# A change to a kernel

A Trainium2 kernel in raw Bass. Each change is traced through the code before it is run; then its result is given, and at the end why.

## The inputs

The reference program's inputs, by name, type and shape:

~~~text
L0_attn_a_x: float32 [8, 512, 128]
L0_attn_a_w_qkv: float32 [384, 128]
L0_attn_a_b_qkv: float32 [384]
L0_attn_a_w_out: float32 [128, 128]
L0_attn_a_b_out: float32 [128]
L0_attn_b_Wq: float32 [128, 128]
L0_attn_b_Wk: float32 [128, 128]
L0_attn_b_Wv: float32 [128, 128]
L0_attn_b_Wo: float32 [128, 128]
L0_ffn_w_gate: int32 [384, 128]
L0_ffn_w_up: int32 [384, 128]
L0_ffn_w_down: int32 [128, 384]
~~~

## The kernel

This version passes the check below. Parts that the changes do not touch are left out, as marked.

~~~python
import math
from contextlib import ExitStack
import concourse.bass as bass
from concourse import mybir
ALU = mybir.AluOpType
ACT = mybir.ActivationFunctionType
F32 = mybir.dt.float32
BF16 = mybir.dt.bfloat16
I32 = mybir.dt.int32
AX_X = mybir.AxisListType.X
P = 128
EPS = 1e-5
NEG = -1e30
QSCALE = 8.0 ** -0.5
CLIP = 1e-8
LOG_CLIP = math.log(CLIP)
DMA = 16
def hybrid_block(nc, x, w_qkv, b_qkv, w_out, b_out, wq_b, wk_b, wv_b, wo_b, w_gate, w_up, w_down, out):
    B, T, D = x.shape
    H, HD = 16, D // 16
    NT = T // P
    FC = w_gate.shape[0] // P
    RATIO = min(8, max(1, T // 64))
    L = T // RATIO
    GPT = P // RATIO
    HH = min(128, int(T * 0.1))
    NK = L + HH
    assert D == P and T == 512 and NK <= P
    Q_PART = (0, 0, 1, 1, 0, 2)
    K_PART = (0, 1, 0, 1, 2, 0)
    NPAIR = len(Q_PART)
    AL = 4
    A_SC = AL + NPAIR * HD
    A_MX = A_SC + 3
    B_SC = NPAIR * HD
    B_MX = B_SC + 3
    TILES = (((0, 0),), ((1, 0), (3, T - P)), ((2, 0),))
    WIDTH = (T, T, T - 2 * P)
    with ExitStack() as ctx:
        def sb(name, shape, dt=F32):
            return ctx.enter_context(nc.sbuf_tensor(name, shape, dt))
        def sem(name):
            return ctx.enter_context(nc.semaphore(name))
        bank = [ctx.enter_context(nc.psum_tensor(f"bank{i}", [P, 512], F32)) for i in range(8)]
        identf = sb("identf", [P, P])
        identb = sb("identb", [P, P], BF16)
        onesf = sb("onesf", [P, P])
# ... lines 48 to 78 left out
        XN = (2, 0, 1, 1)
# ... lines 80 to 119 left out
        NE = 8
        E = setup[:, :].rearrange("p (n t) -> p n t", n=NE)
# ... lines 122 to 125 left out
        Z = sb("Z", [P, H, NT])
# ... lines 127 to 129 left out
        rz = sb("rz", [P, H, NT])
# ... lines 131 to 134 left out
        psum = sb("psum", [P, T])
# ... lines 136 to 147 left out
        part_dram = [nc.dram_tensor(f"part_dram{s}", [B, P, 2, 3, T], BF16, kind="Internal").ap() for s in range(2)]
        x2_dram = nc.dram_tensor("x2_dram", [B, T, D], F32, kind="Internal").ap()
        nm_dram = [nc.dram_tensor(f"nm_dram{s}", [H, 3, T], BF16, kind="Internal").ap() for s in range(2)]
        kcp_dram = nc.dram_tensor("kcp_dram", [P, 3, NK], BF16, kind="Internal").ap()
# ... lines 152 to 189 left out
        s_s2 = [sem(f"scores_minus_max{s}") for s in range(2)]
        s_p = [sem(f"probabilities{s}") for s in range(2)]
        s_pv = [sem(f"heads_weighted{s}") for s in range(2)]
        s_rzo = [sem(f"sums_inverted{s}") for s in range(2)]
# ... lines 194 to 207 left out
        s_nnm = sem("norm_maxima")
        s_ew = sem("norm_exponentials")
        s_rzw = sem("norm_sums_inverted")
        s_wn = sem("token_weights")
        s_wt = sem("token_weights_transposed")
        s_wte = sem("token_weights_in_sbuf")
        s_kw = sem("weighted_tokens")
        s_wrep = sem("weights_repeated")
        s_sc = sem("probabilities_in_place")
        s_scv = sem("probabilities_in_place_by_vector_engine")
        s_ov = [sem(f"four_heads_out_of_psum{s}") for s in range(2)]
        s_tv = [sem(f"four_heads_transposed{s}") for s in range(2)]
        s_ic = sem("influence_columns_summed")
        s_cmp = sem("compressed_sums")
        s_den = sem("compressed_denominators")
        s_rden = sem("compressed_denominators_inverted")
        s_cat = sem("compressed_in_place")
        s_bs = sem("full_scores")
        s_bm = sem("full_maxima")
        s_be = sem("full_exponentials")
        s_bz = sem("full_log_sums")
        s_bt = sem("clip_thresholds")
        s_bn = sem("entropy_sums")
        s_brz = sem("full_sums_inverted")
        s_bi = sem("influences")
        s_imp = sem("importance_steps")
        s_dg = sem("importance_diagonals")
# ... lines 235 to 242 left out
        PT_AT = {0: 0, 1: T, 3: T + T - P, 2: 2 * T}
        def stack_rows(st_, j, base):
            return st_[base + j * HD:base + (j + 1) * HD, :, :]
        with nc.Block() as block:
# ... lines 247 to 312 left out
            def _(act):
                act.preload_act_table_set("natural_log_exp_and_others")
                for n, dst in enumerate((wqkvT[:, 0:P], wqkvT[:, P:2 * P], wqkvT[:, 2 * P:3 * P], woutT[:, :])):
                    act.wait_ge(s_wtr, n + 1)
                    act.activation(dst, bank[n][:, 0:P], ACT.Copy).then_inc(s_wev, 1)
                for i, w in enumerate((wgT, wuT, wdT)):
                    for c in range(FC):
                        n = 4 + i * FC + c
                        act.wait_ge(s_wtr, n + 1)
                        act.activation(w[:, c, :], bank[n % 8][:, 0:P], ACT.Copy).then_inc(s_wev, 1)
            @block.vector
            def _(dve):
                dve.wait_ge(s_const, 3)
                dve.tensor_copy(iota_f[:, :], iota_i[:, :]).then_inc(s_cdve, 1)
                dve.tensor_copy(alibi[:, 0:AL, :], alibi_i[:, :, :]).then_inc(s_cdve, 1)
                dve.wait_ge(s_w, 14 * DMA)
                dve.memset(bank[5][:, :], 0.0)
                dve.tensor_scalar(bqs[:, :], bqk[:, 0:1], QSCALE, None, ALU.mult).then_inc(s_cdve, 1)
                dve.tensor_scalar(wfp[:, :, :], wint[:, :, :], 1.0 / 127.0, None, ALU.mult).then_inc(s_wfp, 1)
            @block.tensor
            def _(pe):
# ... lines 334 to 345 left out
        RING = (bank[0], bank[1], bank[2], bank[6])
        RN = len(RING)
        QROWS = 32
        HPQ = P // QROWS
        INFL_LAG = 6
        NMAIN = NT * H
        LEAD = 1
        A1_PRE = H // 2
        S2_AT = A1_PRE
        A2_AT = S2_AT + 12
        A2_END = A2_AT + 29
        LEAVE_AT = (tuple(min(A2_AT + 3 * (3 * HPQ * (g + 1) + 2) // 5, A2_END) for g in range(H // HPQ)),
                    tuple(S2_AT + 3 * g + 2 for g in range(H // HPQ)))
        TURN_AT = ((32, 38, 45, 51), tuple(n + 3 for n in LEAVE_AT[1]))
        DIVIDE_AT = (tuple(n + 1 for n in TURN_AT[0]), tuple(n + 1 for n in TURN_AT[1]))
        S_TAIL = DIVIDE_AT[1][-1] + 1
        S_GATE_AT = (34, 36, 40)
        S_UP_AT = (43, 47, 50)
        S_DOWN_AT = 52
        A_TAIL = DIVIDE_AT[0][-1] + 1
        P_TAIL = A_TAIL + 8
        DVE_SCALES = 8
        M_TAIL = NMAIN + 2
        STEPS = NMAIN + 10
        def a2_tiles(n):
            return [u for u in range(3 * H) if A2_AT + (3 * u) // 5 == n]
        def s1_heads(h):
            return range(4 * (h - 4), 4 * (h - 4) + 4) if 4 <= h < 8 else ()
        def s2_heads(n):
            g, j = (n - S2_AT) // 3, (n - S2_AT) % 3
            return range(4 * g + 2 * j, 4 * g + 2 * j + 2) if 0 <= g < H // HPQ and j < 2 else ()
        CAUSAL = (((3, 0),), ((0, 0), (2, P)), ((1, 0),))
        def one_pass(i, a, p, m, s):
            with nc.Block() as block:
# ... lines 380 to 412 left out
                    def max_rows(s_, stk, base):
                        sp.wait_ge(s_mp[s_], 2)
                        sp.dma_start(nm_dram[s_], nmp[s_][:, :, :]).then_inc(s_nd[s_], DMA)
                        sp.wait_ge(s_nd[s_], DMA)
                        sp.dma_start(stk[base:base + 3, :, :], nm_dram[s_].rearrange("h r t -> r h t")
                                     ).then_inc(s_mrow[s_], DMA)
# ... lines 419 to 449 left out
                def _(pool):
                    def ln(u):
                        pool.wait_ge(s_mv[u], 1)
                        pool.tensor_tensor(ve[u][:, :], mv[u][:, :, 1], eps[:, :], ALU.add).then_inc(s_ve[u], 1)
                        pool.wait_ge(s_ve[u], 1)
                        pool.tensor_tensor(rstd[u][:, :], ve[u][:, :], neghalf[:, :], ALU.pow).then_inc(s_rs[u], 1)
                    def rest_of(k, c):
                        pool.wait_ge(s_hi[k], c + 1)
                        pool.tensor_tensor(rest[k][:, c, :], qf[k][:, c, :], part[k][:, c, 0, :], ALU.subtract
                                           ).then_inc(s_rest[k], 1)
                    def lows(k):
                        for c in range(2):
                            pool.wait_ge(s_hi[k], 3 + c)
                            pool.tensor_tensor(part[k][:, c, 2, :], rest[k][:, c, :], part[k][:, c, 1, :],
                                               ALU.subtract).then_inc(s_rest[k], 1)
                    def max_rest(k):
                        pool.wait_ge(s_ma[k], 2)
                        pool.tensor_tensor(nmr[k][:, :], nmf[k][:, :], nmp[k][:, 0, :], ALU.subtract
                                           ).then_inc(s_mp[k], 1)
                    def max_low(k):
                        pool.wait_ge(s_ma[k], 3)
                        pool.tensor_tensor(nmp[k][:, 2, :], nmr[k][:, :], nmp[k][:, 1, :], ALU.subtract
                                           ).then_inc(s_mp[k], 1)
                    def influence(n):
                        if n < DVE_SCALES:
                            pool.wait_ge(s_sc, n + 1)
                        else:
                            pool.wait_ge(s_scv, n - DVE_SCALES + 1)
                        pool.wait_ge(s_bi, n + 1)
                        pool.tensor_tensor(psum[:, :], psum[:, :], E[:, n % NE, :], ALU.add).then_inc(s_bi, 1)
                    if m:
                        pool.memset(psum[:, :], 0.0).then_inc(s_bi, 1)
                    if s:
                        pool.wait_ge(s_ka, 1)
                        pool.tensor_tensor(krest[:, :], kcat[:, :], kcp[:, 0, :], ALU.subtract).then_inc(s_kp, 1)
                        pool.wait_ge(s_ka, 2)
                        pool.tensor_tensor(kcp[:, 2, :], krest[:, :], kcp[:, 1, :], ALU.subtract).then_inc(s_kp, 1)
                    if m:
                        ln(2)
                        rest_of(1, 0)
                        rest_of(1, 1)
                        lows(1)
                        for c in range(2):
                            pool.wait_ge(s_vt[1], c + 1)
                            pool.tensor_tensor(kw[:, c, :, :], ktok[:, c, :, :], ktok[:, c, :, :], ALU.mult
                                               ).then_inc(s_sq, 1)
                    for n in range(STEPS):
                        if m and n < NMAIN:
                            h, t = n // NT, n % NT
                            pool.wait_ge(s_bz, n + 1)
                            pool.tensor_tensor(thr[:, h, t:t + 1], lnZ[:, h, t:t + 1], nmB[:, h, t:t + 1],
                                               ALU.subtract).then_inc(s_bt, 1)
                            if n >= INFL_LAG:
                                influence(n - INFL_LAG)
                        if s and n == 1:
                            max_rest(1)
                        if s and n == 2:
                            max_low(1)
                        if a and n == S2_AT + 1:
                            max_rest(0)
                        if a and n == S2_AT + 2:
                            max_low(0)
                        if s and n == S_TAIL + 4:
                            ln(3)
                        if a and n == A_TAIL + 4:
                            ln(1)
                        if p and n == A_TAIL + 5:
                            pool.wait_ge(s_xin, DMA)
                            if a:
                                pool.wait_ge(s_xr[1], 1)
                            for t in range(NT):
                                last = pool.tensor_tensor(xbo[:, t, :], xs[0][:, t, :], bo[:, :], ALU.add)
                            last.then_inc(s_xbo, 1)
                        if p and n == A_TAIL - 1:
                            ln(0)
                        if p and n == P_TAIL + 5:
                            rest_of(0, 0)
                        if p and n == P_TAIL + 7:
                            rest_of(0, 1)
                        if m and n == M_TAIL:
                            for k in range(NMAIN - INFL_LAG, NMAIN):
                                influence(k)
                        if p and n == P_TAIL + 8:
                            lows(0)
                @block.scalar
                def _(act):
                    def ln(u, ps):
                        act.wait_ge(s_xt[u], 1)
                        act.activation(xnT[XN[u]][:, :], ps[:, :], ACT.Copy).then_inc(s_xe[u], 1)
                    def qk(k, c, ps):
                        act.wait_ge(s_proj[k], c + 1)
                        if k == 0 and c == 0 and m:
                            act.wait_ge(s_rest[1], 4)
                        if k == 0:
                            act.activation(qf[k][:, c, :], ps[:, :], ACT.Identity,
                                           bias=bqk[:, 1:2] if c else bqs[:, 0:1],
                                           scale=1.0 if c else QSCALE).then_inc(s_qf[k], 1)
                        else:
                            act.activation(qf[k][:, c, :], ps[:, :], ACT.Copy, scale=1.0 if c else QSCALE
                                           ).then_inc(s_qf[k], 1)
                    def high(k, c):
                        act.wait_ge(s_qf[k], c + 1)
                        if k == 0 and c == 0 and m:
                            act.wait_ge(s_pd[1], DMA)
                        act.activation(part[k][:, c, 0, :], qf[k][:, c, :], ACT.Copy).then_inc(s_hi[k], 1)
                    def mid(k, c):
                        act.wait_ge(s_rest[k], c + 1)
                        act.activation(part[k][:, c, 1, :], rest[k][:, c, :], ACT.Copy).then_inc(s_hi[k], 1)
                    def max_high(k):
                        act.wait_ge(s_mt[k], 1)
                        act.activation(nmf[k][:, :], bank[5][0:H, :], ACT.Copy).then_inc(s_ma[k], 1)
                        act.wait_ge(s_ma[k], 1)
                        act.activation(nmp[k][:, 0, :], nmf[k][:, :], ACT.Copy).then_inc(s_ma[k], 1)
                    def max_mid(k):
                        act.wait_ge(s_mp[k], 1)
                        act.activation(nmp[k][:, 1, :], nmr[k][:, :], ACT.Copy).then_inc(s_ma[k], 1)
                    def leave(k, g):
                        act.wait_ge(s_pv[k], HPQ * (g + 1) * (1 if k else 3))
                        if g:
                            act.wait_ge(s_tv[k], g)
                        elif k == 0 and s:
                            act.wait_ge(s_tv[1], H // HPQ)
                        act.activation(ov[:, :], bank[5][:, :], ACT.Copy).then_inc(s_ov[k], 1)
                    def probabilities(n):
                        h, t = n // NT, n % NT
                        act.wait_ge(s_bn, n + 1)
                        act.wait_ge(s_brz, h + 1)
                        act.activation(E[:, n % NE, :], E[:, n % NE, :], ACT.Copy, scale=rz[:, h, t:t + 1]
                                       ).then_inc(s_sc, 1)
                    def out_t(k, ps):
                        act.wait_ge(s_ot[k], 1)
                        act.activation(oT[k][:, :], ps[:, :], ACT.Copy).then_inc(s_oe[k], 1)
                    def gate(k, c, ps):
                        act.wait_ge(s_g[k], c + 1)
                        act.activation(gated[:, k, c, :], ps[:, :], ACT.Copy).then_inc(s_gc[k], 1)
                    def silu(k):
                        act.wait_ge(s_gc[k], FC)
                        act.activation(gated[:, k, :, :], gated[:, k, :, :], ACT.Silu).then_inc(s_sil[k], 1)
                        act.preload_act_table_set("natural_log_exp_and_others")
# ... lines 589 to 611 left out
                    for n in range(STEPS):
# ... lines 613 to 634 left out
                                               ACT.Exp).then_inc(s_p[0], 1)
                        if m and n < NMAIN:
                            h, t = n // NT, n % NT
                            act.wait_ge(s_bm, n + 1)
                            if n >= NE:
                                act.wait_ge(s_bn, n - NE + 1)
                                act.wait_ge(s_bi, n - NE + 2)
                            act.activation(E[:, n % NE, :], RING[n % RN][:, :], ACT.Exp, bias=nmB[:, h, t:t + 1],
                                           accum_out=Z[:, h, t:t + 1]).then_inc(s_be, 1)
                            act.wait_ge(s_be, n + 1)
                            act.activation(lnZ[:, h, t:t + 1], Z[:, h, t:t + 1], ACT.Ln, scale=CLIP
                                           ).then_inc(s_bz, 1)
                            if INFL_LAG <= n < INFL_LAG + DVE_SCALES:
                                probabilities(n - INFL_LAG)
                        if m:
                            if n in (2, 4):
                                c = (n - 2) // 2
                                act.wait_ge(s_nnm, c + 1)
                                act.activation(ew[:, c, :], bank[7][0:H, :], ACT.Exp, bias=nnm[:, c:c + 1],
                                               accum_out=zw[:, c:c + 1]).then_inc(s_ew, 1)
                            if n in (4, 6):
                                c = (n - 4) // 2
                                act.wait_ge(s_ew, c + 1)
                                act.wait_ge(s_rzw, c + 1)
                                act.activation(ew[:, c, :], ew[:, c, :], ACT.Copy, scale=rzw[:, c:c + 1]
# ... lines 660 to 668 left out
                        if s:
                            if n in LEAVE_AT[1]:
                                leave(1, LEAVE_AT[1].index(n))
                            if n == S_TAIL + 1:
                                out_t(1, bank[7])
                            if n == S_TAIL + 7:
                                ln(3, bank[7])
                            if n - 1 in S_GATE_AT:
                                gate(1, S_GATE_AT.index(n - 1), bank[7])
                            if n == S_GATE_AT[-1] + 2:
                                silu(1)
# ... lines 680 to 705 left out
                def _(dve):
                    def stats(u):
                        for t in range(NT):
                            last = dve.bn_stats(st[u][:, t, :], (xs[0], xs[1], xs[2], xs[3])[u][:, t, :])
                        last.then_inc(s_st[u], 1)
                        dve.wait_ge(s_st[u], 1)
                        for t in range(NT):
                            last = dve.bn_aggr(mv[u][:, t, :], st[u][:, t, :])
                        last.then_inc(s_mv[u], 1)
                    def normalise(u):
                        dve.wait_ge(s_rs[u], 1)
                        if u == 0 and a:
                            dve.wait_ge(s_xt[1], 1)
                        if u == 3 and m:
                            dve.wait_ge(s_xt[2], 1)
                        for t in range(NT):
                            last = dve.tensor_scalar(xn[u // 2][:, t, :], xs[u][:, t, :], mv[u][:, t, 0:1],
                                                     rstd[u][:, t:t + 1], ALU.subtract, ALU.mult)
                        last.then_inc(s_xn[u], 1)
                    def causal_maxima(h):
                        for c, parts in enumerate(CAUSAL):
                            u = 3 * h + c
                            dve.wait_ge(s_s1[0], u + 1)
                            for t, at in parts:
                                last = dve.tensor_reduce(nm[0][:, t, h:h + 1],
                                                         bank[3 + u % 2][:, at:at + (t + 1) * P], AX_X, ALU.max,
                                                         negate=True)
                            last.then_inc(s_m1[0], 1)
                    def norm_four(k, g):
                        dve.wait_ge(s_tv[k], g + 1)
                        ps = bank[7][:, :].rearrange("p (t j e) -> p t j e", t=NT, j=HPQ)
                        dve.reciprocal(rzo[k][:, :, :], ps[:, :, :, HD]).then_inc(s_rzo[k], 1)
                        dve.wait_ge(s_rzo[k], g + 1)
                        dve.tensor_tensor(
                            o[k][:, :, g * HPQ * HD:(g + 1) * HPQ * HD].rearrange("p t (j d) -> p t j d", d=HD),
                            ps[:, :, :, 0:HD],
                            rzo[k][:, :, :].rearrange("p t (j a) -> p t j a", a=1).broadcast_to([P, NT, HPQ, HD]),
                            ALU.mult).then_inc(s_o[k], 1)
                    def residual(u, ps, written, before):
                        dve.wait_ge(written, 1)
                        dve.tensor_tensor(xs[u][:, :, :].rearrange("p t d -> p (t d)"), ps[:, :],
                                          before[:, :, :].rearrange("p t d -> p (t d)"), ALU.add
                                          ).then_inc(s_xr[u], 1)
                    def hidden(k, c, ps):
                        dve.wait_ge(s_g[k], FC + c + 1)
                        dve.wait_ge(s_sil[k], 1)
                        dve.tensor_tensor(gated[:, k, c, :], ps[:, :], gated[:, k, c, :], ALU.mult
                                          ).then_inc(s_hid[k], 1)
                    def entropy(n):
                        h, t = n // NT, n % NT
                        if n:
                            dve.wait_ge(s_bn, n)
                        dve.wait_ge(s_bt, n + 1)
                        dve.scalar_tensor_tensor(out=junk[:, :], in0=RING[n % RN][:, :], scalar=thr[:, h, t:t + 1],
                                                 in1=E[:, n % NE, :], op0=ALU.max, op1=ALU.mult,
                                                 accum_out=acc[:, h, t:t + 1]).then_inc(s_bn, 1)
                        if t == NT - 1:
                            dve.reciprocal(rz[:, h, :], Z[:, h, :]).then_inc(s_brz, 1)
                    def small_maxima(h):
                        dve.wait_ge(s_s1[1], h + 1)
                        dve.tensor_reduce(nm[1][:, :, h], bank[h % 3][:, 0:NT * NK].rearrange(
                            "p (t k) -> p t k", t=NT), AX_X, ALU.max, negate=True).then_inc(s_m1[1], 1)
                    def probabilities(n):
                        h, t = n // NT, n % NT
                        dve.wait_ge(s_bn, n + 1)
                        dve.wait_ge(s_brz, h + 1)
                        dve.tensor_scalar(E[:, n % NE, :], E[:, n % NE, :], rz[:, h, t:t + 1], None, ALU.mult
                                          ).then_inc(s_scv, 1)
                    if m:
                        stats(2)
# ... lines 776 to 783 left out
                    if m:
                        dve.wait_ge(s_sq, 2)
                        dve.tensor_reduce(n2[:, :, :, :].rearrange("p i t h -> p (i t h)"),
                                          kw[:, :, :, :].rearrange("p i t (h d) -> p (i t h) d", d=HD), AX_X,
                                          ALU.add).then_inc(s_n2, 1)
                        dve.wait_ge(s_n2, 1)
                        dve.tensor_scalar(ncl[:, :, :, :], n2[:, :, :, :], 1e-18, None, ALU.max).then_inc(s_n2, 1)
                    for n in range(STEPS):
                        if m and n < NMAIN:
                            h, t = n // NT, n % NT
                            dve.wait_ge(s_bs, n + 1)
                            dve.tensor_reduce(nmB[:, h, t:t + 1], RING[n % RN][:, :], AX_X, ALU.max, negate=True
                                              ).then_inc(s_bm, 1)
                        if m and 2 <= n < NMAIN + 2:
                            entropy(n - 2)
                        if m and INFL_LAG + DVE_SCALES <= n < NMAIN:
                            probabilities(n - INFL_LAG)
                        if a and n < H - A1_PRE:
                            causal_maxima(A1_PRE + n)
                        if m:
                            if n == 0:
                                dve.wait_ge(s_root, 2)
                                dve.reciprocal(nrec[:, :, :, :], nroot[:, :, :, :]).then_inc(s_newton, 1)
                                dve.wait_ge(s_newton, 1)
                                dve.scalar_tensor_tensor(out=nquot[:, :, :, :], in0=n2[:, :, :, :], scalar=0.5,
                                                         in1=nrec[:, :, :, :], op0=ALU.mult, op1=ALU.mult
                                                         ).then_inc(s_newton, 1)
                                dve.wait_ge(s_newton, 2)
                                dve.scalar_tensor_tensor(out=nrm[:, :, :, :], in0=nroot[:, :, :, :], scalar=0.5,
                                                         in1=nquot[:, :, :, :], op0=ALU.mult, op1=ALU.add
                                                         ).then_inc(s_nrm, 1)
                            if n in (2, 4):
# ... lines 816 to 823 left out
                            if n == 9:
                                dve.wait_ge(s_wte, 1)
                                dve.tensor_tensor(kw[:, :, :, :].rearrange("p i t (h d) -> p (i t h) d", d=HD),
                                                  ktok[:, :, :, :].rearrange("p i t (h d) -> p (i t h) d", d=HD),
                                                  wt[:, :, :, :].rearrange("p i t (h a) -> p (i t h) a", a=1
                                                                           ).broadcast_to([P, 2 * NT * H, HD]),
                                                  ALU.mult).then_inc(s_kw, 1)
                            if n == 12:
                                dve.wait_ge(s_cmp, 1)
# ... lines 833 to 839 left out
                                if s:
                                    dve.wait_ge(s_kp, 1)
                                    dve.wait_ge(s_vs, 1)
                                dve.tensor_tensor(kcat[:, 0:L], bank[7][:, 0:L], rden[:, :], ALU.mult).then_inc(s_cat, 1)
                                dve.tensor_tensor(vcat[0:L, :, :],
                                                  bank[7][0:L, 2 * P:3 * P].rearrange("p (h d) -> p h d", d=HD),
                                                  vrden[:, :].rearrange("p (h a) -> p h a", a=1).broadcast_to([L, H, HD]),
                                                  ALU.mult).then_inc(s_cat, 1)
                        if s:
                            if n in DIVIDE_AT[1]:
# ... lines 850 to 861 left out
                        if a:
                            if n in DIVIDE_AT[0]:
                                norm_four(0, DIVIDE_AT[0].index(n))
                            if n == A_TAIL + 3:
                                residual(1, bank[7], s_op[0], xbo)
# ... lines 867 to 877 left out
                        if p:
# ... lines 879 to 883 left out
                            if n == P_TAIL + 7:
                                dve.wait_ge(s_proj[0], 3)
                                if a:
                                    dve.wait_ge(s_pv[0], 3 * H)
                                for t in range(NT):
                                    last = dve.tensor_tensor(
                                        vA[:, t, :, 0:HD],
                                        bank[7][:, t * P:(t + 1) * P].rearrange("p (h d) -> p h d", d=HD),
                                        bv[:, :].rearrange("p (h d) -> p h d", d=HD), ALU.add)
                                last.then_inc(s_vt[0], 1)
                        if m:
                            if n == M_TAIL:
                                for k in range(NMAIN - INFL_LAG, NMAIN):
                                    probabilities(k)
                                dve.wait_ge(s_bn, NMAIN)
                                dve.wait_ge(s_brz, H)
                                dve.tensor_tensor(t1[:, :, :], acc[:, :, :], rz[:, :, :], ALU.mult).then_inc(s_imp, 1)
                                dve.wait_ge(s_imp, 1)
                                dve.scalar_tensor_tensor(out=t2[:, :, :], in0=t1[:, :, :], scalar=LOG_CLIP, in1=thr[:, :, :],
                                                         op0=ALU.add, op1=ALU.subtract).then_inc(s_imp, 1)
                                dve.wait_ge(s_imp, 2)
                                dve.scalar_tensor_tensor(out=t3[:, :, :], in0=t2[:, :, :], scalar=0.4 / 0.3, in1=rz[:, :, :],
                                                         op0=ALU.mult, op1=ALU.add).then_inc(s_imp, 1)
                                dve.wait_ge(s_imp, 3)
                                dve.tensor_reduce(own[:, :], t3[:, :, :].rearrange("p h t -> p t h"), AX_X, ALU.add
                                                  ).then_inc(s_imp, 1)
                            if n == M_TAIL + 2:
                                dve.wait_ge(s_ic, 1)
                                dve.wait_ge(s_imp, 4)
                                dve.tensor_tensor(imp[:, :], own[:, :], bank[0][:, 0:NT], ALU.add).then_inc(s_imp, 1)
                                dve.wait_ge(s_imp, 5)
                                for t in range(NT):
                                    last = dve.tensor_scalar(wrep[:, t, :], identf[:, :], imp[:, t:t + 1], None, ALU.mult)
                                last.then_inc(s_dg, 1)
                            if n == M_TAIL + 4:
                                dve.wait_ge(s_rb, 1)
                                for t in range(NT):
                                    dve.tensor_scalar(E[:, t, 0:T - t * P], bank[6][:, t * P:T], imp[:, t:t + 1], None,
                                                      ALU.is_gt, ALU.add, accum_out=cnt[:, 0, t:t + 1])
                                    dve.scalar_tensor_tensor(out=E[:, 4, t * P:(t + 1) * P],
                                                             in0=bank[6][:, t * P:(t + 1) * P], scalar=imp[:, t:t + 1],
                                                             in1=tri[:, :], op0=ALU.is_equal, op1=ALU.mult,
                                                             accum_out=cnt[:, 1, t:t + 1])
                                    if t:
                                        last = dve.tensor_scalar(E[:, 4 + t, 0:t * P], bank[6][:, 0:t * P],
                                                                 imp[:, t:t + 1], None, ALU.is_ge, ALU.add,
                                                                 accum_out=cnt[:, 2, t:t + 1])
                                    else:
                                        dve.memset(cnt[:, 2, 0:1], 0.0)
                                last.then_inc(s_cnt, 1)
                                dve.wait_ge(s_cnt, 1)
                                dve.tensor_tensor(rank2[:, :], cnt[:, 0, :], cnt[:, 1, :], ALU.add).then_inc(s_cnt, 1)
                                dve.wait_ge(s_cnt, 2)
                                dve.tensor_tensor(rank[:, :], rank2[:, :], cnt[:, 2, :], ALU.add).then_inc(s_cnt, 1)
                                dve.wait_ge(s_cnt, 3)
                                for t in range(NT):
# ... lines 940 to 947 left out
                def _(pe):
                    def ln(u, ps):
                        pe.wait_ge(s_xn[u], 1)
                        for t in range(NT):
                            last = pe.transpose(ps[:, t * P:(t + 1) * P], xn[u // 2][:, t, :], identf[:, :])
                        last.then_inc(s_xt[u], 1)
                    def channels_by(w, k, u, ps):
                        pe.matmul(ps[:, :], w, xnT[XN[u]][:, :], start=True, stop=True).then_inc(s_proj[k], 1)
                    def tokens_by(w, k, u, ps):
                        for t in range(NT):
                            last = pe.matmul(ps[:, t * P:(t + 1) * P], xnT[XN[u]][:, t * P:(t + 1) * P], w,
                                             start=True, stop=True)
                        last.then_inc(s_proj[k], 1)
                    def causal_scores(h):
                        for c, parts in enumerate(CAUSAL):
                            u = 3 * h + c
                            if u >= 2:
                                pe.wait_ge(s_m1[0], u - 1)
                            for t, at in parts:
                                pe.matmul(bank[3 + u % 2][:, at:at + (t + 1) * P],
                                          qst[0][0:A_SC, h, t * P:(t + 1) * P], kst[0][0:A_SC, h, 0:(t + 1) * P],
                                          start=True, stop=True)
                                last = pe.matmul(bank[3 + u % 2][:, at + t * P:at + (t + 1) * P], identb[:, :],
                                                 maskqk[:, :], start=False, stop=True, skip_group_check=True)
                            last.then_inc(s_s1[0], 1)
                    def transpose_max(k):
                        for t in range(NT):
                            last = pe.transpose(bank[5][0:H, t * P:(t + 1) * P], nm[k][:, t, :], identf[:, :])
                        last.then_inc(s_mt[k], 1)
# ... lines 977 to 1004 left out
                    def weigh_hh(h):
                        pe.wait_ge(s_p[1], h + 1)
                        if h >= HPQ and h % HPQ == 0:
                            pe.wait_ge(s_ov[1], h // HPQ)
                        if h == 0 and a:
                            pe.wait_ge(s_ma[0], 1)
                        elif h == 0:
                            pe.wait_ge(s_ma[1], 1)
                        q = QROWS * (h % HPQ)
                        pe.matmul(bank[5][q:q + HD + 1, :], vsm[0:NK, h, :], p2[h % 2][0:NK, :], start=True,
                                  stop=True).then_inc(s_pv[1], 1)
# ... lines 1016 to 1031 left out
                    def full_scores(n):
                        h, t = n // NT, n % NT
                        if n >= RN:
                            pe.wait_ge(s_bn, n - RN + 1)
                        elif RING[n] is bank[6]:
                            pe.wait_ge(s_vt[1], 2)
                        elif n == 0 and s:
                            pe.wait_ge(s_m1[1], H)
                        pe.matmul(RING[n % RN][:, :], qst[1][0:B_SC, h, t * P:(t + 1) * P],
                                  kst[1][0:B_SC, h, :], start=True, stop=True).then_inc(s_bs, 1)
                    def transpose_out(k, ps):
                        pe.wait_ge(s_o[k], H // HPQ)
                        for t in range(NT):
                            last = pe.transpose(ps[:, t * P:(t + 1) * P], o[k][:, t, :], identf[:, :])
                        last.then_inc(s_ot[k], 1)
                    def project_out(k, w, ps):
                        pe.wait_ge(s_oe[k], 1)
                        for t in range(NT):
                            last = pe.matmul(ps[:, t * P:(t + 1) * P], oT[k][:, t * P:(t + 1) * P], w,
                                             start=True, stop=True)
                        last.then_inc(s_op[k], 1)
                    def gate(k, c, ps):
                        if c == 0:
                            pe.wait_ge(s_xe[2 * k + 1], 1)
                        elif k:
                            pe.wait_ge(s_gc[k], c)
                        pe.matmul(ps[:, :], wgT[:, c, :], xnT[k][:, :], start=True, stop=True).then_inc(s_g[k], 1)
                    def up(k, c, ps):
                        if c == 0:
                            pe.wait_ge(s_gc[k], FC)
                        elif k:
                            pe.wait_ge(s_hid[k], c)
                        pe.matmul(ps[:, :], wuT[:, c, :], xnT[k][:, :], start=True, stop=True).then_inc(s_g[k], 1)
                    def down(k, ps):
                        pe.wait_ge(s_hid[k], FC)
                        for t in range(NT):
                            for c in range(FC):
                                last = pe.matmul(ps[:, t * P:(t + 1) * P], gated[:, k, c, t * P:(t + 1) * P],
                                                 wdT[:, c, :], start=(c == 0), stop=(c == FC - 1))
                        last.then_inc(s_dn[k], 1)
                    def small_scores(h):
                        if h >= 3:
                            pe.wait_ge(s_m1[1], h - 2)
                        elif h == 0:
                            pe.wait_ge(s_kc, NPAIR * DMA)
                            pe.wait_ge(s_qsm, NPAIR * DMA)
                        for t in range(NT):
                            last = pe.matmul(bank[h % 3][:, t * NK:(t + 1) * NK],
                                             qsm[0:B_SC, h, t * P:(t + 1) * P], kcst[0:B_SC, h, :],
                                             start=True, stop=True)
                        last.then_inc(s_s1[1], 1)
# ... lines 1083 to 1104 left out
                    for n in range(STEPS):
# ... lines 1106 to 1228 left out
                                ln(0, bank[7])
                            if n == P_TAIL + 2:
                                pe.wait_ge(s_xe[0], 1)
                                channels_by(wqkvT[:, 0:P], 0, 0, bank[7])
                            if n == P_TAIL + 4:
                                pe.wait_ge(s_qf[0], 1)
                                channels_by(wqkvT[:, P:2 * P], 0, 0, bank[7])
                            if n == P_TAIL + 6:
                                pe.wait_ge(s_qf[0], 2)
                                tokens_by(wqkvT[:, 2 * P:3 * P], 0, 0, bank[7])
                        if m:
                            if n == M_TAIL + 1:
                                pe.wait_ge(s_bn, NMAIN)
                                pe.wait_ge(s_bi, NMAIN + 1)
                                for t in range(NT):
                                    last = pe.matmul(bank[0][:, t:t + 1], psum[:, t * P:(t + 1) * P], onesf[:, 0:1],
                                                     start=True, stop=True)
                                last.then_inc(s_ic, 1)
                            if n == M_TAIL + 3:
                                pe.wait_ge(s_dg, 1)
                                for t in range(NT):
                                    last = pe.matmul(bank[6][:, t * P:(t + 1) * P], onesf[:, :], wrep[:, t, :], start=True,
                                                     stop=True)
                                last.then_inc(s_rb, 1)
                            if n == M_TAIL + 5:
                                pe.wait_ge(s_sel, 1)
                                for t in range(NT):
                                    pe.matmul(bank[6][:, 0:HH], ktok[:, 0, t, :], sel[:, t, :], start=(t == 0),
                                              stop=(t == NT - 1))
# ... lines 1258 to 1262 left out
            nc.all_engine_barrier()
        one_pass(-1, False, True, False, False)
        one_pass(0, True, True, False, False)
        one_pass(1, True, True, True, False)
        with nc.Fori(2, B - 1) as batch:
            one_pass(batch, True, True, True, True)
        one_pass(B - 1, True, False, True, True)
        one_pass(B, False, False, True, True)
        one_pass(B + 1, False, False, False, True)
_INS = ['L0_attn_a_x', 'L0_attn_a_w_qkv', 'L0_attn_a_b_qkv', 'L0_attn_a_w_out', 'L0_attn_a_b_out',
        'L0_attn_b_Wq', 'L0_attn_b_Wk', 'L0_attn_b_Wv', 'L0_attn_b_Wo',
        'L0_ffn_w_gate', 'L0_ffn_w_up', 'L0_ffn_w_down']
_OUTS = [((8, 512, 128), 'float32')]
def kernel(**inputs):
# ... lines 1277 to 1282 left out
    for name in _INS:
        a = _np.ascontiguousarray(inputs[name])
        arrays[f"in_{name}_dram"] = a
        args.append(nc.dram_tensor(f"in_{name}_dram", a.shape, _mybir.dt.from_np(a.dtype), kind="ExternalInput").ap())
    for i, (shape, dtype) in enumerate(_OUTS):
        dt = _mybir.dt.from_np(_np.dtype(dtype))
        args.append(nc.dram_tensor(f"out_{i}_dram", shape, dt, kind="ExternalOutput").ap())
# ... lines 1290 to 1294 left out
~~~

## The check

Each version is built for the chip and then run in the instruction-level simulator with its race detector on. The run must end, and the outputs must be finite and agree with the reference within bounds. A version can fail by a data race, a semaphore race, a deadlock, NaN or inf, wrong values, a read of memory that it has not written, or a refusal by the build. The simulator fills memory that was never written with NaN and refuses most reads of bytes that still belong to an earlier tile.

## Change 1, to the kernel above

~~~diff
--- before.py
+++ after.py
@@ -217,6 +217,7 @@
         s_scv = sem("probabilities_in_place_by_vector_engine")
         s_ov = [sem(f"four_heads_out_of_psum{s}") for s in range(2)]
         s_tv = [sem(f"four_heads_transposed{s}") for s in range(2)]
+        s_last = sem("last_head_summed")
         s_ic = sem("influence_columns_summed")
         s_cmp = sem("compressed_sums")
         s_den = sem("compressed_denominators")
@@ -364,7 +365,9 @@
         S_DOWN_AT = 52
         A_TAIL = DIVIDE_AT[0][-1] + 1
         P_TAIL = A_TAIL + 8
-        DVE_SCALES = 8
+        LAST = NMAIN - NT
+        ON_ACT = [n for n in range(LAST) if n < 8 or (n % 3 == 0)]
+        ON_DVE = [n for n in range(LAST) if n not in ON_ACT]
         M_TAIL = NMAIN + 2
         STEPS = NMAIN + 10
         def a2_tiles(n):
@@ -471,10 +474,10 @@
                         pool.tensor_tensor(nmp[k][:, 2, :], nmr[k][:, :], nmp[k][:, 1, :], ALU.subtract
                                            ).then_inc(s_mp[k], 1)
                     def influence(n):
-                        if n < DVE_SCALES:
-                            pool.wait_ge(s_sc, n + 1)
+                        if n in ON_ACT:
+                            pool.wait_ge(s_sc, ON_ACT.index(n) + 1)
                         else:
-                            pool.wait_ge(s_scv, n - DVE_SCALES + 1)
+                            pool.wait_ge(s_scv, ON_DVE.index(n) + 1)
                         pool.wait_ge(s_bi, n + 1)
                         pool.tensor_tensor(psum[:, :], psum[:, :], E[:, n % NE, :], ALU.add).then_inc(s_bi, 1)
                     if m:
@@ -499,8 +502,8 @@
                             pool.wait_ge(s_bz, n + 1)
                             pool.tensor_tensor(thr[:, h, t:t + 1], lnZ[:, h, t:t + 1], nmB[:, h, t:t + 1],
                                                ALU.subtract).then_inc(s_bt, 1)
-                            if n >= INFL_LAG:
-                                influence(n - INFL_LAG)
+                        if m and INFL_LAG <= n < INFL_LAG + LAST:
+                            influence(n - INFL_LAG)
                         if s and n == 1:
                             max_rest(1)
                         if s and n == 2:
@@ -526,9 +529,6 @@
                             rest_of(0, 0)
                         if p and n == P_TAIL + 7:
                             rest_of(0, 1)
-                        if m and n == M_TAIL:
-                            for k in range(NMAIN - INFL_LAG, NMAIN):
-                                influence(k)
                         if p and n == P_TAIL + 8:
                             lows(0)
                 @block.scalar
@@ -644,7 +644,7 @@
                             act.wait_ge(s_be, n + 1)
                             act.activation(lnZ[:, h, t:t + 1], Z[:, h, t:t + 1], ACT.Ln, scale=CLIP
                                            ).then_inc(s_bz, 1)
-                            if INFL_LAG <= n < INFL_LAG + DVE_SCALES:
+                            if n - INFL_LAG in ON_ACT:
                                 probabilities(n - INFL_LAG)
                         if m:
                             if n in (2, 4):
@@ -796,7 +796,7 @@
                                               ).then_inc(s_bm, 1)
                         if m and 2 <= n < NMAIN + 2:
                             entropy(n - 2)
-                        if m and INFL_LAG + DVE_SCALES <= n < NMAIN:
+                        if m and n - INFL_LAG in ON_DVE:
                             probabilities(n - INFL_LAG)
                         if a and n < H - A1_PRE:
                             causal_maxima(A1_PRE + n)
@@ -893,8 +893,15 @@
                                 last.then_inc(s_vt[0], 1)
                         if m:
                             if n == M_TAIL:
-                                for k in range(NMAIN - INFL_LAG, NMAIN):
-                                    probabilities(k)
+                                dve.wait_ge(s_bn, NMAIN)
+                                dve.wait_ge(s_brz, H)
+                                dve.tensor_scalar(E[:, LAST % NE, :], E[:, LAST % NE, :], rz[:, H - 1, 0:1], None,
+                                                  ALU.mult).then_inc(s_last, 1)
+                                for t in range(1, NT):
+                                    dve.wait_ge(s_last, t)
+                                    dve.scalar_tensor_tensor(out=E[:, LAST % NE, :], in0=E[:, LAST % NE + t, :],
+                                                             scalar=rz[:, H - 1, t:t + 1], in1=E[:, LAST % NE, :],
+                                                             op0=ALU.mult, op1=ALU.add).then_inc(s_last, 1)
                                 dve.wait_ge(s_bn, NMAIN)
                                 dve.wait_ge(s_brz, H)
                                 dve.tensor_tensor(t1[:, :, :], acc[:, :, :], rz[:, :, :], ALU.mult).then_inc(s_imp, 1)
@@ -1238,11 +1245,13 @@
                                 tokens_by(wqkvT[:, 2 * P:3 * P], 0, 0, bank[7])
                         if m:
                             if n == M_TAIL + 1:
-                                pe.wait_ge(s_bn, NMAIN)
-                                pe.wait_ge(s_bi, NMAIN + 1)
+                                pe.wait_ge(s_bi, LAST + 1)
+                                pe.wait_ge(s_last, NT)
                                 for t in range(NT):
-                                    last = pe.matmul(bank[0][:, t:t + 1], psum[:, t * P:(t + 1) * P], onesf[:, 0:1],
-                                                     start=True, stop=True)
+                                    pe.matmul(bank[0][:, t:t + 1], psum[:, t * P:(t + 1) * P], onesf[:, 0:1],
+                                              start=True, stop=False)
+                                    last = pe.matmul(bank[0][:, t:t + 1], E[:, LAST % NE, t * P:(t + 1) * P],
+                                                     onesf[:, 0:1], start=False, stop=True)
                                 last.then_inc(s_ic, 1)
                             if n == M_TAIL + 3:
                                 pe.wait_ge(s_dg, 1)
~~~

### Trace

1. The diff, hunk by hunk.
 - New semaphore `s_last`.
 - `DVE_SCALES` gives way to `LAST = NMAIN - NT`, `ON_ACT` and `ON_DVE`, which split the scaling of the E slots between two engines.
 - Pool `influence`: new wait values on `s_sc` and `s_scv`.
 - Pool loop: `influence` runs for 6 <= n < 66, and the tail loop at `M_TAIL` goes.
 - Scalar loop: `probabilities(n - INFL_LAG)` for members of `ON_ACT`.
 - Vector loop: the same for `ON_DVE`.
 - Vector at `M_TAIL`: six `probabilities` calls are replaced by a four-step sum into E slot 4, signalled on `s_last`.
 - Tensor at `M_TAIL + 1`: the waits change, and each column of bank 0 is now a two-matmul group over `psum` and E slot 4.

2. Constants. T = 512, so NT = 4, NMAIN = 64, LAST = 60, M_TAIL = 66, STEPS = 74, NE = 8. `ON_ACT` is 0..7, 9, 12, 15, ..., 57. `ON_DVE` is 8, 10, 11, ..., 58, 59. Together they cover 0..59 once each. Tiles 60..63 are head 15, t = 0..3, in slots 4..7.

3. Is every tile scaled on some trip? The scalar call lies inside `if m and n < NMAIN`, so n reaches 63 and n - 6 reaches 57. The last member of `ON_ACT` is 57, since 58 and 59 are not multiples of 3. The vector call is guarded only by `m` and membership, so tiles 58 and 59 run at n = 64 and 65. None is dropped.

4. Do the counts match? `s_sc` is raised once per scalar call in rising n, so tile 9, index 8 in `ON_ACT`, is the ninth increment and the pool waits for 9. `s_scv`: tile 8 has index 0, waits for 1; tile 59 waits for `len(ON_DVE)`. Each semaphore has one incrementing engine, so no foreign increment can meet a wait. Of the names changed, `s_bi` stays pool-only.

5. Could the scalar engine now wait for a vector result that waits for it? At n = 63 it runs `probabilities(57)`: `s_bn >= 58` and `s_brz >= 15`. The latter comes from `entropy(59)` at vector step 61. Before this, the scalar engine has waited `s_bm >= 64`, raised by the vector engine at the top of step 63. So step 61 is already past. In the middle, n = 18, tile 12, h = 3: `s_brz >= 4` follows `entropy(15)` at step 17, and `s_bm >= 19` lies after it. In general the tile's head ends at most at n - 3, whose entropy runs at step n - 1. The new waits add no edge that was not already implied.

6. Vector side: `probabilities(n - 6)` follows `entropy(n - 2)` in the same step and needs at most `entropy(n - 3)`. At n = 65, tile 59 needs `s_bn >= 60` and `s_brz >= 15`; both were met earlier. Pool at n = 64 and 65 waits for those two vector calls, near the head of vector steps 64 and 65. The printed vector waits on pool work before that concern earlier pool steps (ln(0) at 52, ln(1) at 57). No cycle appears.

7. Slot reuse. The scalar engine writes tile n after `s_bi >= n - 6`, which is the memset plus influences 0..n - 8. For n = 60 it waits for 54: influence 52 has read slot 4, and the pool had waited for the scaling of 52. For n = 63 it waits for 57, covering influence 55; that runs at pool step 61, ahead of the pool's step 63. So the writer of a slot comes after both possible scalers and the reader.

8. The tail on the vector engine. `wait_ge(s_bn, NMAIN)` covers all entropy reads, and each `entropy(n)` followed `s_bt`, hence `s_bz`, hence `s_be`, so the Exp writes of slots 4..7 have landed. `wait_ge(s_brz, H)` covers `rz[:, 15, :]`. The first instruction scales slot 4 by `rz[:, 15, 0:1]`. For t = 1, 2, 3 the wait is `s_last >= t` and the instruction forms slot(4 + t) * rz[15, t] + slot 4.
 The Trainium skill warns that a same-engine read-after-write on the vector engine needs a semaphore; these waits supply it each time. The output equals `in1` elementwise with two tensor inputs, both starting at partition 0, so there is no shifted overlap and no quadrant mismatch. The final value is 4.

9. Does anything else touch slots 4..7 then? Pool influences stop at 59, and influence 59 reads slot 3. The scalar engine's last E write is tile 63, and its last scaling is tile 57, slot 1. Nothing collides.

10. The removed tensor wait `s_bn, NMAIN` protected bank 0, last read by `entropy(60)`, from the new matmul. Now `s_last >= 4` stands there, and its increments follow the vector engine's own `s_bn >= 64`. The protection survives through that chain. `s_bi >= 61` is the memset plus sixty influences, the final state of `psum`.

11. Accumulation in bank 0. Per column t: `start=True` on `psum`, then `start=False` on E slot 4, same column, same 128 partitions. The skill's PSUM page says a first matmul clears the bits of the whole bank over the written quadrants, data kept. The column's bit is set by its first matmul, and its second adds before column t + 1 clears anything. Only one group is open at a time, and a finished column needs no bit. Shapes: 128 x 128 stationary, 128 x 1 moving, K = 128. The declaration of `setup`, under E, is not printed, so E's dtype cannot be read off; its use gives no contradiction.

12. Later writes. At `M_TAIL + 4` the vector engine overwrites slots of E after `s_rb`, and already after `s_ic`, raised by the last matmul that reads slot 4; matmuls complete in program order. Slots 0..3 were last read by influences 56..59, covered by `s_bi >= 61` ahead of `s_ic`.

13. Values: the column sum over heads 0..14 from `psum` plus the weighted head 15 equals the old sum, with another rounding order only. The importance ranking could feel a rounding change only where two scores nearly tie.

14. The per-pass handling of semaphores is in unprinted lines, so whether `s_last` returns to zero between passes cannot be traced; no printed line excludes it.

15. Weighing. Every traced access closes. The riskiest new access is the tensor engine reading E slot 4 and writing bank 0 without `s_bn`; `pe.wait_ge(s_last, NT)` closes both. The forecast is a pass, with the unprinted semaphore reset as the main doubt.

Verdict before the run: it passes the check (chance of passing: 86 in 100).

### Result

The version passed the check.

## Why change 1 passed

A near version deadlocked:

~~~text
DeadlockException: Deadlock detected!
simulate(): machine quiescent with 7 timeline(s) still parked — deadlock:
  Core 0: PL waits for ACT, ACT waits for PL.
  The program has branches, so an instruction said to be still to come may never run.
  Core 0: PL is stuck at I-1709 (EventSemaphore, just before kernel.py:482): probabilities_in_place (Sem215) is 33 and must be >= 34. ACT I-4469 (Activation, kernel.py:577) would add 1, but comes 46 instructions after I-2408, where ACT is stuck; 98 more instructions would add to it.
[cut]
~~~

From that version to this one:

~~~diff
--- before.py
+++ after.py
@@ -367,5 +367,5 @@
         P_TAIL = A_TAIL + 8
         LAST = NMAIN - NT
-        ON_ACT = [n for n in range(LAST) if n < 8 or (n % 2 == 0)]
+        ON_ACT = [n for n in range(LAST) if n < 8 or (n % 3 == 0)]
         ON_DVE = [n for n in range(LAST) if n not in ON_ACT]
         M_TAIL = NMAIN + 2
~~~

The easiest break was a tile given to the scalar engine that it never scales. Its call `if n - INFL_LAG in ON_ACT:` sits inside `if m and n < NMAIN:`, so n ends at 63 and tile 57 is the last it can scale. The vector call tests only `if m and n - INFL_LAG in ON_DVE:`, and the pool goes on to n = 65, tile 59.

`n < 8 or (n % 3 == 0)` puts 0..7 and 9, 12, ..., 57 in `ON_ACT`, 25 tiles, all within reach. Tiles 58 and 59 go to the vector engine at n = 64 and 65.

With `(n % 2 == 0)` the list holds 0..7 and 8, 10, ..., 58, 34 tiles. Tile 58 needs n = 64, so one pass raises `s_sc` only 33 times, while `influence(58)` waits for `ON_ACT.index(58) + 1` = 34. The message shows those numbers: `probabilities_in_place` "is 33 and must be >= 34". The Activation that would add 1 lies beyond where ACT is stuck, so it is likely a later pass's, with ACT held by its wait on the pool; the message does not name that wait.

The rule comes from the code: each tile the consumer waits for must be one its producer's guard lets through.

On a chip. No chip run of this version is shown, and a pass in the simulator leaves that open.

The trace in hindsight. Step 3 decided it: the scalar call's n "reaches 63 and n - 6 reaches 57", and 58 and 59 fall to the vector engine. The near version breaks at that point, with tile 58. Recounted: `ON_ACT` has 25 members and `ON_DVE` 35, 60 in all; the pool's final `s_bi` is 61, as step 10 says.

Step 14 rested on left-out lines about the return of `s_last` to zero; the pass settles that doubt for the simulator. Step 11 left E's dtype open, and step 13 the effect of rounding near ties; the build and the value check accepted both for the tested inputs.

To carry over. When work is split between engines by a list of indices, compare the largest index in each list with the last trip that engine's own guard allows, and with the count the consumer waits for.
